# Phase 1 of the decoder layer: moving the normalised-row transposes and the hT copy one group ahead, with the ACT, DVE and PE steps reordered to match

A Trainium2 kernel in raw Bass, reviewed for correctness before it was run.

## The reference

~~~python
import numpy as np
import jax
import jax.numpy as jnp
def _softmax(x, axis=-1):
    return jax.nn.softmax(x, axis=axis)
def _gelu(x):
    return jax.nn.gelu(x, approximate=True)
def _silu(x):
    return jax.nn.silu(x)
def _sigmoid(x):
    return jax.nn.sigmoid(x)
def _layernorm(x, axis=-1, eps=1e-05):
    m = jnp.mean(x, axis=axis, keepdims=True)
    v = jnp.var(x, axis=axis, keepdims=True)
    return (x - m) / jnp.sqrt(v + eps)
def _scatter_add(tgt, idx, src, axis=0):
    return tgt.at[idx].add(src)
def _segment_sum(src, seg, n):
    return jax.ops.segment_sum(src, seg, n)
kernel_name = 'mk_decoder_postln_d1_seqx_r8_2612d7'
def setup_inputs(seed: int=0):
    np.random.seed(seed)
    _w = jnp.asarray
    def _rec_inputs():
        import jax
        import jax.numpy as jnp
        _rk = jax.random.key(seed)
        x = -0.0002928 + 1 * jax.random.normal(jax.random.fold_in(_rk, 1), (128, 64, 128), jnp.float32)
        _lenS = 64 - jax.random.randint(jax.random.fold_in(_rk, 7), (128,), 0, max(1, 64 // 4) + 1, jnp.int32)
        _lenS2 = 64 - jax.random.randint(jax.random.fold_in(_rk, 8), (128,), 0, max(1, 64 // 4) + 1, jnp.int32)
        _ctx_1024P = jax.random.normal(jax.random.fold_in(_rk, 11), (128, 16, 128), jnp.float32)
        _ctx_1024c = jax.random.dirichlet(jax.random.fold_in(_rk, 511), 0.3 * jnp.ones((16,), jnp.float32), (128, 64))
        _ctx_1024t = jnp.einsum('bsk,bkd->bsd', _ctx_1024c, _ctx_1024P)
        _ctx_1024t = _ctx_1024t * jax.lax.rsqrt(jnp.mean(jnp.square(_ctx_1024t)) + 1e-12) * 0.953939
        ctx_1024 = -1.39393e-06 + 0.999914 * (_ctx_1024t + 0.3 * jax.random.normal(jax.random.fold_in(_rk, 611), (128, 64, 128), jnp.float32))
        _validS = jnp.arange(64)[None, :] < _lenS[:, None]
        _validS2 = jnp.arange(64)[None, :] < _lenS2[:, None]
        _causal = jnp.tril(jnp.ones((64, 64), dtype=bool))
        mask_BxS2_ik0 = jnp.where(jnp.broadcast_to(_validS2[:, :], (128, 64)), 0, 1).astype(jnp.int32)
        return (x, ctx_1024, mask_BxS2_ik0)
    x, ctx_1024, mask_BxS2_ik0 = _rec_inputs()
    def _L0_attn_setup():
        import jax, jax.numpy as jnp
        import numpy as np
        D_MODEL, N_HEADS, D_FF = (128, 16, 512)
        SCALE = 0.1
        NUM_BITS = 8
        LEVELS = 1 << NUM_BITS
        HALF = LEVELS // 2
        MAX_EXP = 4
        EPS = 1e-05
        def pow2_weight(key, shape, max_exp=MAX_EXP):
            k1, k2 = jax.random.split(key)
            sign = jax.random.randint(k1, shape, -1, 2).astype(jnp.float32)
            e = jax.random.randint(k2, shape, max_exp, max_exp + 4).astype(jnp.float32)
            return sign * jnp.exp2(-e)
        def _layernorm(x, g, b):
            mu = jnp.mean(x, axis=-1, keepdims=True)
            var = jnp.var(x, axis=-1, keepdims=True)
            return (x - mu) * jax.lax.rsqrt(var + EPS) * g + b
        def _lookup_act(x):
            grid = (jnp.arange(LEVELS, dtype=jnp.float32) - HALF) * SCALE
            table = jax.nn.gelu(grid)
            idx = jnp.clip(jnp.round(x / SCALE).astype(jnp.int32) + HALF, 0, LEVELS - 1)
            return table[idx]
        def _linear_attention(x, wq, wk, wv, wo):
            B, S, D = x.shape
            H, Dh = (N_HEADS, D // N_HEADS)
            q = (x @ wq).reshape(B, S, H, Dh)
            k = (x @ wk).reshape(B, S, H, Dh)
            v = (x @ wv).reshape(B, S, H, Dh)
            phi_q = jax.nn.elu(q) + 1.0
            phi_k = jax.nn.elu(k) + 1.0
            kv = jnp.einsum('bshd,bshe->bhde', phi_k, v)
            z = jnp.sum(phi_k, axis=1)
            num = jnp.einsum('bshd,bhde->bshe', phi_q, kv)
            den = jnp.einsum('bshd,bhd->bsh', phi_q, z)[..., None] + 1e-06
            out = (num / den).reshape(B, S, D)
            return out @ wo
        key = jax.random.key(seed)
        ks = jax.random.split(key, 8)
        x = jax.random.normal(ks[0], (4, 256, D_MODEL), dtype=jnp.float32)
        return {'x': x, 'ln1_g': jnp.ones((D_MODEL,), jnp.float32), 'ln1_b': jnp.zeros((D_MODEL,), jnp.float32), 'wq': pow2_weight(ks[1], (D_MODEL, D_MODEL)), 'wk': pow2_weight(ks[2], (D_MODEL, D_MODEL)), 'wv': pow2_weight(ks[3], (D_MODEL, D_MODEL)), 'wo': pow2_weight(ks[4], (D_MODEL, D_MODEL)), 'ln2_g': jnp.ones((D_MODEL,), jnp.float32), 'ln2_b': jnp.zeros((D_MODEL,), jnp.float32), 'w1': pow2_weight(ks[5], (D_MODEL, D_FF)), 'w2': pow2_weight(ks[6], (D_FF, D_MODEL))}
    _L0_attn_all = _L0_attn_setup()
    _L0_attn_in = {k: v for k, v in _L0_attn_all.items() if k in ('ln1_g', 'ln1_b', 'wq', 'wk', 'wv', 'wo', 'ln2_g', 'ln2_b', 'w1', 'w2')}
    del _L0_attn_all
    def _L0_xattn_setup():
        import jax, jax.numpy as jnp
        import numpy as np
        B, S, D, H = (2, 256, 128, 16)
        DK = D // H
        SQRT_DK = DK ** 0.5
        NEG = -1000000000.0
        key = jax.random.key(seed)
        ks = jax.random.split(key, 7)
        scale = 1.0 / np.sqrt(D)
        return {'x': jax.random.normal(ks[0], (B, S, D), jnp.float32), 'encoder_output': jax.random.normal(ks[1], (B, S, D), jnp.float32), 'mask': jax.random.randint(ks[2], (B, S), 0, 2, jnp.int32), 'WQ': jax.random.normal(ks[3], (D, D), jnp.float32) * scale, 'WK': jax.random.normal(ks[4], (D, D), jnp.float32) * scale, 'WV': jax.random.normal(ks[5], (D, D), jnp.float32) * scale, 'WO': jax.random.normal(ks[6], (D, D), jnp.float32) * scale}
    _L0_xattn_all = _L0_xattn_setup()
    _L0_xattn_in = {k: v for k, v in _L0_xattn_all.items() if k in ('WQ', 'WK', 'WV', 'WO')}
    del _L0_xattn_all
    def _L0_ffn_setup():
        import jax, jax.numpy as jnp
        import numpy as np
        E = 8
        K = 2
        D = 128
        B, N = (4, 512)
        DC = 64
        key = jax.random.key(seed)
        ks = jax.random.split(key, 6)
        x = jax.random.normal(ks[0], (B, N, D), jnp.float32)
        cond = jax.random.normal(ks[1], (B, N, DC), jnp.float32)
        mask = jnp.ones((B, N), jnp.float32)
        W_shared = jax.random.normal(ks[2], (D, D), jnp.float32) * 0.02
        W_expert = jax.random.normal(ks[3], (D, D), jnp.float32) * 0.02
        W_gate = jax.random.normal(ks[4], (D, E - 1), jnp.float32) * 0.02
        bias = jnp.zeros((D,), jnp.float32)
        return dict(x=x, cond=cond, mask=mask, W_shared=W_shared, W_expert=W_expert, W_gate=W_gate, bias=bias)
    _L0_ffn_all = _L0_ffn_setup()
    _L0_ffn_in = {k: v for k, v in _L0_ffn_all.items() if k in ('cond', 'mask', 'W_shared', 'W_expert', 'W_gate', 'bias')}
    del _L0_ffn_all
    return {'x': x, 'ctx_1024': ctx_1024, 'mask_BxS2_ik0': mask_BxS2_ik0, 'L0_attn_ln1_g': _L0_attn_in['ln1_g'], 'L0_attn_ln1_b': _L0_attn_in['ln1_b'], 'L0_attn_wq': _L0_attn_in['wq'], 'L0_attn_wk': _L0_attn_in['wk'], 'L0_attn_wv': _L0_attn_in['wv'], 'L0_attn_wo': _L0_attn_in['wo'], 'L0_attn_ln2_g': _L0_attn_in['ln2_g'], 'L0_attn_ln2_b': _L0_attn_in['ln2_b'], 'L0_attn_w1': _L0_attn_in['w1'], 'L0_attn_w2': _L0_attn_in['w2'], 'L0_xattn_WQ': _L0_xattn_in['WQ'], 'L0_xattn_WK': _L0_xattn_in['WK'], 'L0_xattn_WV': _L0_xattn_in['WV'], 'L0_xattn_WO': _L0_xattn_in['WO'], 'L0_ffn_cond': _L0_ffn_in['cond'], 'L0_ffn_mask': _L0_ffn_in['mask'], 'L0_ffn_W_shared': _L0_ffn_in['W_shared'], 'L0_ffn_W_expert': _L0_ffn_in['W_expert'], 'L0_ffn_W_gate': _L0_ffn_in['W_gate'], 'L0_ffn_bias': _L0_ffn_in['bias']}
def reference(x, ctx_1024, mask_BxS2_ik0, L0_attn_ln1_g, L0_attn_ln1_b, L0_attn_wq, L0_attn_wk, L0_attn_wv, L0_attn_wo, L0_attn_ln2_g, L0_attn_ln2_b, L0_attn_w1, L0_attn_w2, L0_xattn_WQ, L0_xattn_WK, L0_xattn_WV, L0_xattn_WO, L0_ffn_cond, L0_ffn_mask, L0_ffn_W_shared, L0_ffn_W_expert, L0_ffn_W_gate, L0_ffn_bias):
    import jax
    import jax.numpy as jnp
    def _L0_attn_ref(x, ln1_g, ln1_b, wq, wk, wv, wo, ln2_g, ln2_b, w1, w2):
        import jax, jax.numpy as jnp
        import numpy as np
        D_MODEL, N_HEADS, D_FF = (128, 16, 512)
        SCALE = 0.1
        NUM_BITS = 8
        LEVELS = 1 << NUM_BITS
        HALF = LEVELS // 2
        MAX_EXP = 4
        EPS = 1e-05
        def pow2_weight(key, shape, max_exp=MAX_EXP):
            k1, k2 = jax.random.split(key)
            sign = jax.random.randint(k1, shape, -1, 2).astype(jnp.float32)
            e = jax.random.randint(k2, shape, max_exp, max_exp + 4).astype(jnp.float32)
            return sign * jnp.exp2(-e)
        def _layernorm(x, g, b):
            mu = jnp.mean(x, axis=-1, keepdims=True)
            var = jnp.var(x, axis=-1, keepdims=True)
            return (x - mu) * jax.lax.rsqrt(var + EPS) * g + b
        def _lookup_act(x):
            grid = (jnp.arange(LEVELS, dtype=jnp.float32) - HALF) * SCALE
            table = jax.nn.gelu(grid)
            idx = jnp.clip(jnp.round(x / SCALE).astype(jnp.int32) + HALF, 0, LEVELS - 1)
            return table[idx]
        def _linear_attention(x, wq, wk, wv, wo):
            B, S, D = x.shape
            H, Dh = (N_HEADS, D // N_HEADS)
            q = (x @ wq).reshape(B, S, H, Dh)
            k = (x @ wk).reshape(B, S, H, Dh)
            v = (x @ wv).reshape(B, S, H, Dh)
            phi_q = jax.nn.elu(q) + 1.0
            phi_k = jax.nn.elu(k) + 1.0
            kv = jnp.einsum('bshd,bshe->bhde', phi_k, v)
            z = jnp.sum(phi_k, axis=1)
            num = jnp.einsum('bshd,bhde->bshe', phi_q, kv)
            den = jnp.einsum('bshd,bhd->bsh', phi_q, z)[..., None] + 1e-06
            out = (num / den).reshape(B, S, D)
            return out @ wo
        x = x + _linear_attention(_layernorm(x, ln1_g, ln1_b), wq, wk, wv, wo)
        h = _layernorm(x, ln2_g, ln2_b)
        x = x + _lookup_act(h @ w1) @ w2
        return x
    def _L0_xattn_ref(x, encoder_output, mask, WQ, WK, WV, WO):
        import jax, jax.numpy as jnp
        import numpy as np
        B, S, D, H = (2, 256, 128, 16)
        DK = D // H
        SQRT_DK = DK ** 0.5
        NEG = -1000000000.0
        b, s, d = x.shape
        q = (x @ WQ).reshape(b, s, H, DK).transpose(0, 2, 1, 3)
        k = (encoder_output @ WK).reshape(b, s, H, DK).transpose(0, 2, 1, 3)
        v = (encoder_output @ WV).reshape(b, s, H, DK).transpose(0, 2, 1, 3)
        scores = jnp.einsum('bhqd,bhkd->bhqk', q, k) / SQRT_DK
        future = jnp.triu(jnp.ones((s, s), jnp.int32), 1)
        m = mask[:, None, :, None] + future[None, None, :, :]
        scores = jnp.where(m != 0, NEG, scores)
        attn = jax.nn.softmax(scores, axis=-1)
        ctx = jnp.einsum('bhqk,bhkd->bqhd', attn, v).reshape(b, s, d)
        return ctx @ WO
    def _L0_ffn_ref(x, cond, mask, W_shared, W_expert, W_gate, bias):
        import jax, jax.numpy as jnp
        import numpy as np
        E = 8
        K = 2
        D = 128
        B, N = (4, 512)
        DC = 64
        b, n, d = x.shape
        T = b * n
        xf = x.reshape(T, d)
        scores = jax.nn.softmax(xf @ W_gate, axis=-1)
        expert_weights, _ = jax.lax.top_k(scores, K)
        expert_weights = expert_weights / expert_weights.sum(-1, keepdims=True)
        expert_indices = (jnp.arange(T * K) % E).reshape(T, K)
        te = expert_indices.reshape(-1)
        w = expert_weights.reshape(-1)
        capacity = K * T // E
        order = jnp.argsort(te, stable=True)
        sorted_e = te[order]
        hist = jnp.bincount(te, length=E)
        starts = jnp.concatenate([jnp.zeros((1,), hist.dtype), jnp.cumsum(hist)[:-1]])
        pos = jnp.arange(T * K) - starts[sorted_e]
        valid = pos < capacity
        dest = jnp.where(valid, sorted_e * capacity + pos, E * capacity)
        tok = order // K
        gathered = jnp.zeros((E * capacity + 1, d), x.dtype).at[dest].set(xf[tok])
        gathered = gathered[:-1]
        y = gathered @ W_expert.T
        contrib = w[order][:, None] * y[jnp.minimum(dest, E * capacity - 1)]
        moe_out = jnp.zeros((T, d), x.dtype).at[tok].add(jnp.where(valid[:, None], contrib, 0.0))
        shared = xf @ W_shared.T
        out = (shared + moe_out + bias).reshape(b, n, d)
        return out
    x = _layernorm(x + _L0_attn_ref(x, L0_attn_ln1_g, L0_attn_ln1_b, L0_attn_wq, L0_attn_wk, L0_attn_wv, L0_attn_wo, L0_attn_ln2_g, L0_attn_ln2_b, L0_attn_w1, L0_attn_w2), axis=-1)
    x = _layernorm(x + _L0_xattn_ref(x, ctx_1024, mask_BxS2_ik0, L0_xattn_WQ, L0_xattn_WK, L0_xattn_WV, L0_xattn_WO), axis=-1)
    x = _layernorm(x + _L0_ffn_ref(x, L0_ffn_cond, L0_ffn_mask, L0_ffn_W_shared, L0_ffn_W_expert, L0_ffn_W_gate, L0_ffn_bias), axis=-1)
    return x
_drawn_inputs = setup_inputs
def setup_inputs(seed=0):
    import zlib
    import numpy as np
    out = dict(_drawn_inputs(seed))
    spreads = {'L0_attn_ln1_g': (1.0, 0.6),
     'L0_attn_ln1_b': (0.0, 0.8),
     'L0_attn_ln2_g': (1.0, 0.6),
     'L0_attn_ln2_b': (0.0, 2.0),
     'L0_ffn_bias': (0.0, 0.1)}
    factors = {'L0_attn_wq': 8.0,
     'L0_attn_wk': 8.0,
     'L0_attn_wv': 6.595,
     'L0_attn_wo': 6.545,
     'L0_ffn_W_gate': 64.0}
    for name, (base, spread) in spreads.items():
        noise = np.random.default_rng([zlib.crc32(name.encode()), seed]).standard_normal(out[name].shape)
        drawn = base * np.exp(spread * noise) if base else spread * noise
        out[name] = jnp.asarray(drawn.astype(out[name].dtype))
    for name, factor in factors.items():
        out[name] = (out[name] * factor).astype(out[name].dtype)
    return out
~~~

## The kernel before

This version passed the check below.

Parts that the change does not touch are left out, as marked.

~~~python
from contextlib import ExitStack
import numpy as np
import concourse.bass as bass
from concourse import mybir
F32 = mybir.dt.float32
BF16 = mybir.dt.bfloat16
I32 = mybir.dt.int32
F32R = mybir.dt.float32r
ALU = mybir.AluOpType
ACT = mybir.ActivationFunctionType
AX = mybir.AxisListType
P = 128
B, S, D = 128, 64, 128
H = 16
DH = D // H
FF = 512
NF = FF // P
NT = B * S // P
TG = 4
NG = NT // TG
GW = TG * P
HV = DH + 1
HH = H // 2
FH = D // 2
HDMA = 5
KEXP = 4 * HH * TG * S
KDMA = 2 * HDMA * 16
NE = 7
TOPW = 8
EPS = 1e-5
DEN_EPS = 1e-6
LEVELS = 256
HALF = LEVELS // 2
QSTEP = 0.1
ROUND = 1.5 * 2.0 ** 23
NEG = -2.0 ** 32
LOWEST = -3.0e38
def decoder_layer(nc, x, ctx, mask, ln1_g, ln1_b, wq, wk, wv, wo, ln2_g, ln2_b, w1, w2,
                  xq, xk, xv, xo, w_shared_t, w_expert_t, w_gate, bias, out):
    es = ExitStack()
    def sb(name, shape, dt=F32):
        return es.enter_context(nc.sbuf_tensor(name, shape, dt))
    def pb(name, shape, dt=F32):
        return es.enter_context(nc.psum_tensor(name, shape, dt))
    def sem(name):
        return es.enter_context(nc.semaphore(name))
# ... lines 47 to 49 left out
    with es:
        X = sb("X", [P, NT, D])
# ... lines 52 to 104 left out
        ctx_in = [sb(f"ctx_in{i}", [P, TG, D]) for i in range(2)]
        y_in = xn
        yT = hT[0]
        cT = hT[1]
        q_bd = [sb(f"q_bd{i}", [P, 2, 2 * TG, P], F32R) for i in range(2)]
        k_sb = sb("k_sb", [P, 2, 2 * TG * S], F32R)
# ... lines 111 to 124 left out
        with ExitStack() as early_memory:
            X1 = early_memory.enter_context(nc.sbuf_tensor("X1", [P, NT, D], F32))
            arena = early_memory.enter_context(nc.sbuf_tensor("arena", [P, KEXP], F32))
        k_exp = [sb(f"k_exp{i}", [P, 4, HH, TG * S], F32R) for i in (1, 0)][::-1]
        used = 0
        def part(*shape):
            nonlocal used
            size = int(np.prod(shape))
            used += size
            flat = arena[:, used - size:used]
# ... lines 135 to 145 left out
        def bank(i):
            return pair[i // 2][:, i % 2, :]
        w1_loaded, w_loaded = sem("w1_loaded"), sem("w_loaded")
        x_loaded = [sem(f"x_loaded{i}") for i in range(2)]
        ctx_loaded = [sem(f"ctx_loaded{i}") for i in range(2)]
        out_stored = sem("out_stored")
        const_step, const_ready, const_dve = sem("const_step"), sem("const_ready"), sem("const_dve")
        passed = {e.engine: sem(f"passed_{n}") for n, e in
                  (("act", nc.scalar), ("dve", nc.vector), ("pool", nc.gpsimd), ("sp", nc.sync))}
        class Norm:
            def __init__(self, name):
                self.stats, self.mv, self.eps, self.rstd, self.offs, self.done = (
                    sem(f"{name}_{n}") for n in ("stats", "mv", "eps", "rstd", "offs", "done"))
        ln1, ln2, ln_a, ln_b, ln_c = (Norm(n) for n in ("ln1", "ln2", "ln_a", "ln_b", "ln_c"))
        xn_xposed, hT_ready = sem("xn_xposed"), sem("hT_ready")
        q_done, kv_done = sem("q_done"), sem("kv_done")
        expq_ready, expk_ready, v_ready = sem("expq_ready"), sem("expk_ready"), sem("v_ready")
        negq_ready, mink_ready = sem("negq_ready"), sem("mink_ready")
        phiq_ready, phik_ready = sem("phiq_ready"), sem("phik_ready")
        kvsum_done, kvm_ready, num_done = sem("kvsum_done"), sem("kvm_ready"), sem("num_done")
        den_ready, rec_ready, att_ready = sem("den_ready"), sem("rec_ready"), sem("att_ready")
        att_xposed, attT_ready, proj_done = sem("att_xposed"), sem("attT_ready"), sem("proj_done")
        projsb_ready = sem("projsb_ready")
        x1_ready, xs_ready = sem("x1_ready"), sem("xs_ready")
        h2_xposed, h2T_ready = sem("h2_xposed"), sem("h2T_ready")
# ... lines 171 to 193 left out
        def after(eng, semaphore, count):
            if not isinstance(count, int) or count > 0:
                eng.wait_ge(semaphore, count)
        def apart(eng):
            eng.sem_inc(passed[eng.engine])
        def early(s):
            return isinstance(s, int) and s < 0
        def next_phase(s):
            return s + 2 - NG if isinstance(s, int) and NG <= s + 2 < NG + 2 else None
        def pipeline(eng, step, first=-1, last=NG):
            for s in range(first, 2):
# ... lines 205 to 210 left out
        def exists(g):
            return not isinstance(g, int) or 0 <= g < NG
        def tiles(g):
            return bass.ds(g * TG, TG)
# ... lines 215 to 242 left out
        def ln_rows_act(act, ln, g, rows, outs, rstd, offs):
            act.wait_ge(ln.offs, g * 2 + 2)
            apart(act)
            for t in range(TG):
                last = nc.scalar.activation(outs(t), rows(t), ACT.Identity, bias=offs[:, t:t + 1],
                                            scale=rstd[:, t:t + 1])
            last.then_inc(ln.done, 1)
        def ln_rows(dve, ln, g, rows, outs, mv, rstd):
            dve.wait_ge(ln.rstd, g + 1)
            for t in range(TG):
                last = nc.vector.tensor_scalar(outs(t), rows(t), mv[:, t, 0:1], rstd[:, t:t + 1],
                                               ALU.subtract, ALU.mult)
            last.then_inc(ln.done, 1)
        weights1_sp = [(w_kv[:, 0:D], wk), (w_kv[:, D:2 * D], wv), (w_o[:, :], wo)]
        weights1_act = [(affine[:, 0:1], ln1_g), (affine[:, 1:2], ln1_b), (w_q[:, :], wq)]
        weights = [(affine[:, 2:3], ln2_g), (affine[:, 3:4], ln2_b), (w_1[:, :], w1),
                   (w_2[:, :, :], w2.rearrange("(f p) d -> p f d", p=P)),
                   (w_xq[:, :], xq), (w_xk[:, :], xk), (w_xv[:, :], xv), (w_xo[:, :], xo),
                   (w_moe[:, 0:D], w_shared_t), (w_moe[:, D:2 * D], w_expert_t),
                   (w_moe[:, 2 * D:], w_gate), (bias_bc[:, :], bias.partition_broadcast(P)),
                   (mask_i[:, :], mask)]
        PHASE1_WEIGHTS = 16 * (len(weights1_sp) + len(weights1_act))
        ALL_WEIGHTS = 16 * len(weights)
        @block.sync
        def _(sp):
# ... lines 268 to 272 left out
            def store(g):
                sp.wait_ge(ln_c.done, g + 1)
                sp.dma_start(out_tiles[:, tiles(g), :], X[:, tiles(g), :]).then_inc(out_stored, 16)
            load_x(0, 0)
            for dst, src in weights1_sp:
                sp.dma_start(dst, src).then_inc(w1_loaded, 16)
            load_x(1, 1)
            for dst, src in weights:
# ... lines 281 to 286 left out
            def spread_k(g, q):
                sp.wait_ge(klow_ready, g + 1)
                apart(sp)
                after(sp, s_done, g * TG - TG)
                if isinstance(g, int) and g < 2:
                    sp.wait_ge(zeroed, g + 1)
                for b in range(2):
# ... lines 294 to 311 left out
        def _(pool):
# ... lines 313 to 318 left out
            def deviation1(g, p):
                ln_deviation(pool, ln1, g, mv[p], veps, rstd[p])
            select = nc.gpsimd.affine_select
            nc.gpsimd.memset(minus_half[:, :], -0.5)
# ... lines 323 to 331 left out
            for i in range(2):
                const(nc.gpsimd.memset(v_ext[i][:, :, :, :], 0.0))
                for b in range(2):
                    half = v_ext[i][b * S:(b + 1) * S, :, b, :].rearrange("p t (h e) -> p t h e", e=HV)
                    const(nc.gpsimd.memset(half[:, :, :, DH:HV], 1.0))
                pool.sem_inc(const_ready)
                deviation1(i, i)
            const(nc.gpsimd.memset(causal[:, :, :], 0.0))
# ... lines 340 to 349 left out
            for i in range(2):
# ... lines 351 to 354 left out
                const(nc.gpsimd.memset(moe_e[i][:, :, D + NE:], LOWEST))
            pool.sem_inc(const_ready)
            def phase1(s, p):
                if exists(s + 2) and not early(s):
                    deviation1(s + 2, p)
                if next_phase(s) is not None:
                    ln_deviation(pool, ln2, next_phase(s), mv[p], veps, rstd[p])
                if exists(s - 2):
                    r = s - 2
                    pool.wait_ge(projsb_ready, r + 1)
                    apart(pool)
                    nc.gpsimd.tensor_tensor(X1[:, tiles(r), :], X[:, tiles(r), :],
# ... lines 367 to 371 left out
            def phase2(s, p):
                if exists(s + 2) and not early(s):
                    ln_deviation(pool, ln2, s + 2, mv[p], veps, rstd[p])
                if exists(s - 1):
                    after(pool, ln_a.done, s - 2)
                    ln_deviation(pool, ln_a, s - 1, mv_b, veps_b, rstd_b[1 - p])
                    ln_offset(pool, ln_a, s - 1, mv_b, negm_b, rstd_b[1 - p], offs_b[1 - p])
            def copy_y(g, p):
                pool.wait_ge(ln_a.done, g + 1)
                pool.wait_ge(h2_xposed, NG - 1 if isinstance(g, int) and g == 0 else NG)
                after(pool, y_xposed, g - 1)
                apart(pool)
# ... lines 384 to 395 left out
            def phase3(s, p):
                if exists(s + 2) and not early(s):
                    copy_y(s + 2, p)
                g, q = s + 1, 1 - p
# ... lines 400 to 408 left out
                if exists(s - 1):
                    r = s - 1
                    pool.wait_ge(ln_b.done, r + 1)
                    after(pool, moe_ready, r * TG)
                    for t in range(TG):
# ... lines 414 to 416 left out
                if exists(s - 2):
                    after(pool, ln_c.done, s - 2)
                    ln_deviation(pool, ln_c, s - 2, mv_c, veps_c, rstd_c)
                    ln_offset(pool, ln_c, s - 2, mv_c, negm_c, rstd_c, offs_c)
            pipeline(pool, phase1, last=NG + 1)
            for s in range(2):
                phase2(s, s)
                last = zero(k_exp[0], range(2 * s, 2 * s + 2))
            last.then_inc(zeroed, 1)
            pipeline(pool, phase2, first=2, last=NG - 2)
            copy_y(0, 0)
            copy_y(1, 1)
            phase2(NG - 1, 1)
            pool.wait_ge(w_loaded, ALL_WEIGHTS)
            phase3(-1, 1)
            phase2(NG, 0)
            pool.wait_ge(ln2.done, NG)
            zero(k_exp[1], range(4)).then_inc(zeroed, 1)
            pool.wait_ge(ln_a.done, NG)
            pipeline(pool, phase3, first=0, last=NG + 1)
        @block.scalar
        def _(act):
            for dst, src in weights1_act:
                act.dma_start(dst, src).then_inc(w1_loaded, 16)
            nc.scalar.preload_act_table(ACT.Exp)
            def phase1(s, p):
                g, q, r = s + 1, 1 - p, s - 1
                if exists(g):
                    if isinstance(g, int) and g == 0:
                        act.wait_ge(w1_loaded, PHASE1_WEIGHTS)
                        act.wait_ge(const_ready, 2)
                    act.wait_ge(xn_xposed, g + 1)
                    after(act, q_done, g - 1)
                    nc.scalar.activation(hT[q][:, :], bank(0), ACT.Identity, bias=affine[:, 1:2],
                                         scale=affine[:, 0:1]).then_inc(hT_ready, 1)
                if exists(s - 2):
                    act.wait_ge(proj_done, s - 1)
                    after(act, x1_ready, s - 2)
                    nc.scalar.activation(proj_sb[:, :, :].rearrange("p t d -> p (t d)"), bank(4),
                                         ACT.Copy).then_inc(projsb_ready, 1)
                if exists(r):
                    act.wait_ge(att_xposed, r + 1)
                    after(act, proj_done, r)
                    nc.scalar.activation(attT[:, :], bank(4), ACT.Copy).then_inc(attT_ready, 1)
                if exists(g):
                    act.wait_ge(kv_done, g + 1)
                    after(act, phiq_ready, g - 1)
                    kv = pair[3][:, :, :].rearrange("p a (t c) -> p (a t) c", c=2 * D)
                    nc.scalar.activation(expqk[q][:, 1, :].rearrange("p (t d) -> p t d", d=D),
                                         kv[:, :, 0:D], ACT.Exp).then_inc(expk_ready, 1)
                    after(act, kvsum_done, g * TG - TG)
                    for b in range(2):
                        rows = slice(b * S, (b + 1) * S)
                        last = nc.scalar.activation(
                            v_ext[q][rows, :, b, :].rearrange("p t (h e) -> p t h e", e=HV)[:, :, :, 0:DH],
                            kv[rows, :, D:2 * D].rearrange("p t (h e) -> p t h e", e=DH), ACT.Copy)
                    last.then_inc(v_ready, 1)
                    act.wait_ge(q_done, g + 1)
                    nc.scalar.activation(expqk[q][:, 0, :], bank(1), ACT.Relu, scale=-1.0)\
                        .then_inc(negq_ready, 1)
                    act.wait_ge(negq_ready, g + 1)
                    nc.scalar.activation(expqk[q][:, 0, :], expqk[q][:, 0, :], ACT.Exp,
                                         scale=-1.0).then_inc(expq_ready, 1)
            def round_up(s, f):
                k = s * NF + f
                act.wait_ge(up_done, k + 1)
                after(act, low_ready, k - 1)
                nc.scalar.activation(rnd[f % 2][:, :], bank(2 + f), ACT.Copy, bias=ROUND,
                                     scale=1.0 / QSTEP).then_inc(rnd_ready, 1)
            def gelu(s, p, f):
                act.wait_ge(lev_ready, s * NF + f + 1)
                nc.scalar.activation(gel[:, p, f, :], lev[f % 2][:, :], ACT.Gelu_apprx_tanh,
                                     scale=QSTEP).then_inc(gel_ready, 1)
            def phase2(s, p):
                g, q = s + 1, 1 - p
                if exists(s):
                    round_up(s, 0)
                    round_up(s, 1)
                    after(act, down_done, s - 1)
                    for f in range(2, NF):
                        round_up(s, f)
                        gelu(s, p, f - 2)
                if exists(s - 2):
                    o = s - 2
                    ln_rows_act(act, ln_a, o, lambda t: X[:, o * TG + t, :],
                                lambda t: X[:, o * TG + t, :], rstd_b[p], offs_b[p])
                if exists(g):
                    act.wait_ge(h2_xposed, g + 1)
                    after(act, up_done, g * NF - NF)
                    nc.scalar.activation(hT[q][:, :], bank(0), ACT.Identity, bias=affine[:, 3:4],
                                         scale=affine[:, 2:3]).then_inc(h2T_ready, 1)
                if exists(s):
                    gelu(s, p, NF - 2)
                    gelu(s, p, NF - 1)
            def probabilities(n, par):
                for half in range(2):
                    act.wait_ge(sub_ready, n * 2 + half + 1)
                    apart(act)
                    part = s_sub[par][:, 512 * half:512 * (half + 1)]
                    nc.scalar.activation(part, part, ACT.Exp, scale=row_scale[:, bass.ds(n, 1)])\
                        .then_inc(exp_ready, 1)
            def copy_pT(n, par):
                act.wait_ge(p_xposed, n + 1)
                after(act, pv_done, n - 1)
                nc.scalar.activation(pT[par], pair[par][:, :, :].rearrange("p a c -> p (a c)"),
                                     ACT.Copy).then_inc(pT_ready, 1)
            def phase3(s, p, slots=range(TG)):
                nxt, prev, q = s + 1, s - 1, 1 - p
                for t in slots:
                    if t == 0 and exists(nxt):
                        act.wait_ge(c_xposed, nxt + 1)
                        after(act, xv_done, nxt)
                        nc.scalar.activation(cT[:, :], bank(5), ACT.Copy).then_inc(cT_ready, 1)
                        act.wait_ge(y_xposed, nxt + 1)
                        after(act, xq_done, nxt)
                        nc.scalar.activation(yT[:, :], bank(4), ACT.Copy).then_inc(yT_ready, 1)
                    if exists(s):
                        copy_pT(s * TG + t, t % 2)
                    if t == 0 and exists(nxt):
                        act.wait_ge(xk_done, nxt + 1)
                        if exists(s):
                            act.wait_ge(kexp_ready, s + 1)
                            act.wait_ge(kexp_loaded[p], (s - p) * (KDMA // 2) + KDMA)
                        nc.scalar.activation(k_sb[:, 0, :], bank(5), ACT.Copy)\
                            .then_inc(khigh_ready, 1)
                    if t == 0 and exists(prev):
                        act.wait_ge(xatt_xposed, prev + 1)
                        after(act, xproj_done, prev)
                        nc.scalar.activation(attT[:, :], bank(6), ACT.Copy).then_inc(xattT_ready, 1)
                    if t == TG - 1 and exists(s - 2):
                        o = s - 2
# ... lines 548 to 551 left out
                    if t == 1 and exists(nxt):
                        act.wait_ge(xq_done, nxt + 1)
                        after(act, s_done, nxt * TG - TG)
                        for b in range(2):
                            rows = slice(b * S, (b + 1) * S)
                            last = nc.scalar.activation(
                                q_bd[q][rows, 0, :, rows],
                                bank(4)[rows, :].rearrange("p (n k) -> p n k", k=S), ACT.Copy)
                        last.then_inc(qhigh_ready, 1)
                    if t == 2 and exists(nxt):
                        after(act, pv_done, nxt * TG - TG)
                        act.wait_ge(xv_done, nxt + 1)
                        for h in range(2):
                            rows = slice(h * S, (h + 1) * S)
                            last = nc.scalar.activation(
                                v2[q][rows, :, :, h, 0:DH],
                                bank(4)[rows, :].rearrange("p (b i e) -> p b i e", i=HH, e=DH),
                                ACT.Copy)
                        last.then_inc(v2_ready, 1)
                    if t == 2 and exists(prev):
                        act.wait_ge(y2_xposed, prev + 1)
                        after(act, moe_done, prev * TG)
                        nc.scalar.activation(y2T[:, :], bank(6), ACT.Copy).then_inc(y2T_ready, 1)
                    if t == TG - 1 and exists(prev):
                        act.wait_ge(topd_ready, prev + 1)
# ... lines 577 to 583 left out
            phase1(NG, 0)
            phase1(NG + 1, 1)
            pipeline(act, phase2, first=0, last=NG - 1)
            nc.scalar.preload_act_table(ACT.Exp)
            act.wait_ge(const_dve, 3)
            act.wait_ge(const_ready, 3)
            phase3(-1, 1, slots=(0, 1))
            phase2(NG, 0)
            phase3(-1, 1, slots=range(2, TG))
            phase2(NG + 1, 1)
            act.wait_ge(down_done, NG)
            pipeline(act, phase3, first=0, last=NG + 1)
        @block.vector
        def _(dve):
            def statistics1(g, p):
                dve.wait_ge(x_loaded[p], (g - p) * 8 + 16)
                ln_statistics(dve, ln1, g, lambda t: X[:, g * TG + t, :], stats, mv[p],
                              ln1.done, g - 1)
            def rows1(g, p):
                after(dve, xn_xposed, g - 1)
                ln_rows(dve, ln1, g, lambda t: X[:, g * TG + t, :], lambda t: xn[p][:, t, :],
                        mv[p], rstd[p])
            for g in range(2):
                statistics1(g, g)
            for g in range(2):
                rows1(g, g)
            dve.wait_ge(const_ready, 1)
            def constants():
                dve.wait_ge(w_loaded, ALL_WEIGHTS)
                nc.vector.tensor_scalar(row_scale[:, :], mask_i[:, :], 0.0, float(DH) ** -0.5,
                                        ALU.is_equal, ALU.mult).then_inc(const_dve, 1)
                dve.wait_ge(const_ready, 3)
                nc.vector.tensor_copy(ident_bf[:, :], ident[:, :]).then_inc(const_dve, 1)
                nc.vector.tensor_copy(causal_bf[:, :], causal[:, :, :].rearrange("p h k -> p (h k)"))\
                    .then_inc(const_dve, 1)
            def statistics2(g, p):
                dve.wait_ge(x1_ready, g + 1)
                used = (ln1.done, NG - 1 + g) if isinstance(g, int) and g < 2 \
                    else (ln2.done, g - 1)
                ln_statistics(dve, ln2, g, lambda t: X1[:, g * TG + t, :], stats, mv[p], *used)
            def kv_sum(n, t):
                dve.wait_ge(kvsum_done, n + 1)
                after(dve, num_done, n - 1)
                nc.vector.tensor_tensor(
                    kv_m[t % 2][:, :, :],
                    bank(2 + t % 2)[:, 0:2 * H * HV].rearrange("p (b c) -> p b c", b=2),
                    head_mask[:, :, :].rearrange("p h e -> p (h e)").unsqueeze(1)
                    .broadcast_to([P, 2, H * HV]), ALU.mult).then_inc(kvm_ready, 1)
            def attend(s, p, half):
                k = s * 2 + half
                dve.wait_ge(num_done, k * 2 + 2)
                if half == 0:
                    after(dve, att_xposed, s - 1)
                src = bank(5)[:, 0:2 * H * HV].rearrange("p (c e) -> p c e", e=HV)
                nc.vector.tensor_scalar(den[:, :], src[:, :, DH], DEN_EPS, None, ALU.add)\
                    .then_inc(den_ready, 1)
                dve.wait_ge(den_ready, k + 1)
                nc.vector.reciprocal(rec[:, :], den[:, :]).then_inc(rec_ready, 1)
                dve.wait_ge(rec_ready, k + 1)
                nc.vector.tensor_tensor(
                    att[p][:, 2 * half:2 * half + 2, :].rearrange("p t (h e) -> p (t h) e", e=DH),
                    src[:, :, 0:DH], rec[:, :].unsqueeze(2).broadcast_to([P, 2 * H, DH]),
                    ALU.mult).then_inc(att_ready, 1)
            def phase1(s, p):
                g, q, r = s + 1, 1 - p, s - 2
                if exists(s):
                    kv_sum(s * TG, 0)
                    kv_sum(s * TG + 1, 1)
                if exists(s + 2) and not early(s):
                    statistics1(s + 2, p)
                if next_phase(s) is not None:
                    statistics2(next_phase(s), p)
                if exists(s):
                    kv_sum(s * TG + 2, 2)
                    attend(s, p, 0)
                    kv_sum(s * TG + 3, 3)
                if exists(s + 2) and not early(s):
                    rows1(s + 2, p)
                if exists(g):
                    dve.wait_ge(expk_ready, g + 1)
                    nc.vector.tensor_scalar(expqk[q][:, 1, :], expqk[q][:, 1, :], 1.0, None, ALU.min)\
                        .then_inc(mink_ready, 1)
                if exists(s):
                    attend(s, p, 1)
                if exists(g):
                    dve.wait_ge(mink_ready, g + 1)
                    dve.wait_ge(v_ready, g + 1)
                    kv = pair[3][:, :, :].rearrange("p a (t c) -> p (a t) c", c=2 * D)
                    nc.vector.scalar_tensor_tensor(
                        phi_k[q][:, :, :], kv[:, :, 0:D], 1.0,
                        expqk[q][:, 1, :].rearrange("p (t d) -> p t d", d=D), ALU.add, ALU.max)\
                        .then_inc(phik_ready, 1)
                    dve.wait_ge(expq_ready, g + 1)
                    after(dve, num_done, g * TG - TG)
                    nc.vector.scalar_tensor_tensor(phi_q[q][:, :], bank(1), 1.0, expqk[q][:, 0, :],
                                                   ALU.add, ALU.max).then_inc(phiq_ready, 1)
            def quantise(k, f):
                dve.wait_ge(rnd_ready, k + 1)
                after(dve, gel_ready, k - 1)
                nc.vector.tensor_scalar(lev[f % 2][:, :], rnd[f % 2][:, :], ROUND, -float(HALF),
                                        ALU.subtract, ALU.max).then_inc(low_ready, 1)
                dve.wait_ge(low_ready, k + 1)
                nc.vector.tensor_scalar(lev[f % 2][:, :], lev[f % 2][:, :], HALF - 1.0, None,
                                        ALU.min).then_inc(lev_ready, 1)
            def phase2(s, p):
                g, q, r = s + 1, 1 - p, s - 1
                if exists(s):
                    for f in range(NF // 2):
                        quantise(s * NF + f, f)
                if exists(g):
                    after(dve, h2_xposed, g - 1)
                    ln_rows(dve, ln2, g, lambda t: X1[:, g * TG + t, :], lambda t: xn[q][:, t, :],
                            mv[q], rstd[q])
                if exists(s):
                    for f in range(NF // 2, NF):
                        quantise(s * NF + f, f)
                if exists(s + 2) and not early(s):
                    statistics2(s + 2, p)
                if exists(r):
# ... lines 703 to 710 left out
            def xattend(n, p, t):
# ... lines 712 to 714 left out
                dve.wait_ge(xrec_ready, n + 1)
                nc.vector.tensor_tensor(att[p][:, t, :].rearrange("p (h e) -> p h e", e=DH),
                                        src[:, :, 0:DH],
                                        rec[:, 0:H].unsqueeze(2).broadcast_to([P, H, DH]),
# ... lines 719 to 791 left out
            def phase3(s, p, slots=range(TG)):
                prev, old, q = s - 1, s - 2, 1 - p
                for t in slots:
# ... lines 795 to 799 left out
                    if t == 3 and exists(prev):
                        dve.wait_ge(y2b_ready, prev + 1)
                        after(dve, ln_c.done, prev - 1)
                        for u in range(2):
                            collect(prev * TG + u, u, q)
                    if exists(s) if t < TG - 1 else exists(s + 1):
                        shift(s * TG + t + 1, (t + 1) % 2)
                    if t == 1 and exists(prev):
# ... lines 808 to 812 left out
                        ln_statistics(dve, ln_b, prev, lambda t: X[:, prev * TG + t, :],
                                      stats_b, mv_b, ln_b.done, prev)
                    if t == 2 and exists(old):
                        mixture(old, p)
# ... lines 817 to 844 left out
        def _(pe):
            pe.wait_ge(w1_loaded, PHASE1_WEIGHTS)
            pe.wait_ge(const_ready, 1)
            def transposes(src, dst, done):
                for t in range(TG):
                    last = nc.tensor.transpose(dst[:, P * t:P * (t + 1)], src[:, t, :], ident[:, :])
                last.then_inc(done, 1)
            def kv_products(s, p, t):
                n = s * TG + t
                if t == 0:
                    pe.wait_ge(phik_ready, s + 1)
                    pe.wait_ge(v_ready, s + 1)
                after(pe, kvm_ready, n - 1)
                nc.tensor.matmul(bank(2 + t % 2)[:, 0:2 * H * HV], phi_k[p][:, t, :],
                                 v_ext[p][:, t, :, :].rearrange("p b c -> p (b c)"),
                                 start=True, stop=True).then_inc(kvsum_done, 1)
            def numerators(s, p, t):
                pe.wait_ge(kvm_ready, s * TG + t + 1)
                if t == 0:
                    pe.wait_ge(phiq_ready, s + 1)
                if t % 2 == 0:
                    after(pe, att_ready, s * 2 + t // 2)
                for b in range(2):
                    last = nc.tensor.matmul(
                        bank(5)[b * S:(b + 1) * S, H * HV * (t % 2):H * HV * (t % 2 + 1)],
                        phi_q[p][:, P * t + b * S:P * t + (b + 1) * S], kv_m[t % 2][:, b, :],
                        start=True, stop=True)
                last.then_inc(num_done, 1)
            def phase1(s, p):
                g, q, r = s + 1, 1 - p, s - 1
                if exists(s):
                    kv_products(s, p, 0)
                    kv_products(s, p, 1)
                if exists(g):
                    pe.wait_ge(ln1.done, g + 1)
                    after(pe, hT_ready, g)
                    transposes(xn[q], bank(0), xn_xposed)
                if exists(s):
                    numerators(s, p, 0)
                    kv_products(s, p, 2)
                    numerators(s, p, 1)
                if exists(r):
                    pe.wait_ge(att_ready, r * 2 + 2)
                    after(pe, projsb_ready, r)
                    transposes(att[q], bank(4), att_xposed)
                if exists(s):
                    kv_products(s, p, 3)
                if exists(g):
                    pe.wait_ge(hT_ready, g + 1)
                    after(pe, phik_ready, g)
                    for t in range(TG):
                        last = nc.tensor.matmul(
                            pair[3][:, t // 2, 2 * D * (t % 2):2 * D * (t % 2 + 1)],
                            hT[q][:, P * t:P * (t + 1)], w_kv[:, :], start=True, stop=True)
                    last.then_inc(kv_done, 1)
                if exists(s):
                    numerators(s, p, 2)
                    numerators(s, p, 3)
                if exists(g):
                    after(pe, phiq_ready, g)
                    nc.tensor.matmul(bank(1), w_q[:, :], hT[q][:, :], start=True, stop=True)\
                        .then_inc(q_done, 1)
                if exists(r):
                    pe.wait_ge(attT_ready, r + 1)
                    for t in range(TG):
                        last = nc.tensor.matmul(bank(4)[:, P * t:P * (t + 1)],
                                                attT[:, P * t:P * (t + 1)], w_o[:, :],
                                                start=True, stop=True)
                    last.then_inc(proj_done, 1)
            def up(s, p, f):
                after(pe, rnd_ready, s * NF - NF + f + 1)
                nc.tensor.matmul(bank(2 + f), w_1[:, P * f:P * (f + 1)], hT[p][:, :],
                                 start=True, stop=True).then_inc(up_done, 1)
            def phase2(s, p, blocks=range(NF)):
                g, q, r = s + 1, 1 - p, s - 1
                if exists(s):
                    pe.wait_ge(h2T_ready, s + 1)
                    for f in blocks:
                        if isinstance(s, int) and s == 0 and f == 2:
                            pe.wait_ge(projsb_ready, NG)
                        up(s, p, f)
                for t in range(TG):
                    if t == 2 and exists(g):
                        pe.wait_ge(ln2.done, g + 1)
                        after(pe, h2T_ready, g)
                        transposes(xn[q], bank(0), h2_xposed)
                    if exists(r):
                        if t == 0:
# ... lines 933 to 962 left out
            def weigh_values(n, t, p):
# ... lines 964 to 972 left out
                last.then_inc(pv_done, 1)
            def project_qk(src, w, dst, done):
                for half in range(2):
                    for b in range(2):
                        last = nc.tensor.matmul(
# ... lines 978 to 980 left out
                            start=True, stop=True)
                last.then_inc(done, 1)
            def project_v():
                for u in range(2 * TG):
# ... lines 985 to 993 left out
            def phase3(s, p, slots=range(TG)):
                g, q, r = s + 1, 1 - p, s - 1
                for t in slots:
# ... lines 997 to 1015 left out
                    if t == 1 and exists(r):
                        pe.wait_ge(xattT_ready, r + 1)
                        for u in range(TG):
                            last = nc.tensor.matmul(bank(6)[:, P * u:P * (u + 1)],
                                                    attT[:, P * u:P * (u + 1)], w_xo[:, :],
                                                    start=True, stop=True)
                        last.then_inc(xproj_done, 1)
# ... lines 1023 to 1035 left out
                    if t == 0 and exists(r):
                        pe.wait_ge(xatt_ready, r * TG + TG)
                        after(pe, moe_ready, s * TG - TG)
                        transposes(att[q], bank(6), xatt_xposed)
                    if t == 1 and exists(g):
                        pe.wait_ge(yT_ready, g + 1)
# ... lines 1042 to 1046 left out
                    if t == 2 and exists(r):
                        pe.wait_ge(ln_b.done, r + 1)
                        transposes(y2, bank(6), y2_xposed)
                    if t == 3 and exists(r):
# ... lines 1051 to 1061 left out
            phase1(NG, 0)
            pe.wait_ge(att_ready, 2 * NG)
            phase2(0, 0, blocks=(2, 3))
            pipeline(pe, phase2, first=1, last=NG - 1)
            pe.wait_ge(rnd_ready, NF * NG)
            pe.wait_ge(const_ready, 3)
            pe.wait_ge(const_dve, 3)
            phase3(-1, 1, slots=(0, 1))
# ... lines 1070 to 1073 left out
_ORDER = ["x", "ctx_1024", "mask_BxS2_ik0", "L0_attn_ln1_g", "L0_attn_ln1_b", "L0_attn_wq",
# ... lines 1075 to 1077 left out
def kernel(**inputs):
# ... lines 1079 to 1093 left out
    for n in _ORDER:
        v = np.ascontiguousarray(a[n])
        arrays[f"in_{n}"] = v
        args.append(nc.dram_tensor(f"in_{n}", v.shape, mybir.dt.from_np(v.dtype),
                                   kind="ExternalInput").ap())
    args.append(nc.dram_tensor("out_rows", (tokens, width), F32, kind="ExternalOutput").ap())
# ... lines 1100 to 1103 left out
~~~

## The change

The change takes the transpose of the layer-normed rows and the scaled copy into `hT` off the critical path of phase 1. Group 0 is prepared in a prologue, and step `s` then prepares group `s + 2` at its end, so the key/value projection of group `s + 1` can start as soon as the step begins. PE issues `kv_done` before the numerators. ACT evacuates keys and values before `attT`, and DVE computes `rows1(s + 2)` after `phi_k`. The arithmetic and the semaphores stay the same.

~~~diff
--- before.py
+++ after.py
@@ -438,27 +438,23 @@
         def _(act):
             for dst, src in weights1_act:
                 act.dma_start(dst, src).then_inc(w1_loaded, 16)
             nc.scalar.preload_act_table(ACT.Exp)
+            def rows_h(g, p):
+                act.wait_ge(xn_xposed, g + 1)
+                after(act, q_done, g - 1)
+                nc.scalar.activation(hT[p][:, :], bank(0), ACT.Identity, bias=affine[:, 1:2],
+                                     scale=affine[:, 0:1]).then_inc(hT_ready, 1)
+            act.wait_ge(w1_loaded, PHASE1_WEIGHTS)
+            act.wait_ge(const_ready, 2)
+            rows_h(0, 0)
             def phase1(s, p):
                 g, q, r = s + 1, 1 - p, s - 1
-                if exists(g):
-                    if isinstance(g, int) and g == 0:
-                        act.wait_ge(w1_loaded, PHASE1_WEIGHTS)
-                        act.wait_ge(const_ready, 2)
-                    act.wait_ge(xn_xposed, g + 1)
-                    after(act, q_done, g - 1)
-                    nc.scalar.activation(hT[q][:, :], bank(0), ACT.Identity, bias=affine[:, 1:2],
-                                         scale=affine[:, 0:1]).then_inc(hT_ready, 1)
                 if exists(s - 2):
                     act.wait_ge(proj_done, s - 1)
                     after(act, x1_ready, s - 2)
                     nc.scalar.activation(proj_sb[:, :, :].rearrange("p t d -> p (t d)"), bank(4),
                                          ACT.Copy).then_inc(projsb_ready, 1)
-                if exists(r):
-                    act.wait_ge(att_xposed, r + 1)
-                    after(act, proj_done, r)
-                    nc.scalar.activation(attT[:, :], bank(4), ACT.Copy).then_inc(attT_ready, 1)
                 if exists(g):
                     act.wait_ge(kv_done, g + 1)
                     after(act, phiq_ready, g - 1)
                     kv = pair[3][:, :, :].rearrange("p a (t c) -> p (a t) c", c=2 * D)
@@ -470,14 +466,21 @@
                         last = nc.scalar.activation(
                             v_ext[q][rows, :, b, :].rearrange("p t (h e) -> p t h e", e=HV)[:, :, :, 0:DH],
                             kv[rows, :, D:2 * D].rearrange("p t (h e) -> p t h e", e=DH), ACT.Copy)
                     last.then_inc(v_ready, 1)
+                if exists(r):
+                    act.wait_ge(att_xposed, r + 1)
+                    after(act, proj_done, r)
+                    nc.scalar.activation(attT[:, :], bank(4), ACT.Copy).then_inc(attT_ready, 1)
+                if exists(g):
                     act.wait_ge(q_done, g + 1)
                     nc.scalar.activation(expqk[q][:, 0, :], bank(1), ACT.Relu, scale=-1.0)\
                         .then_inc(negq_ready, 1)
                     act.wait_ge(negq_ready, g + 1)
                     nc.scalar.activation(expqk[q][:, 0, :], expqk[q][:, 0, :], ACT.Exp,
                                          scale=-1.0).then_inc(expq_ready, 1)
+                if exists(s + 2):
+                    rows_h(s + 2, p)
             def round_up(s, f):
                 k = s * NF + f
                 act.wait_ge(up_done, k + 1)
                 after(act, low_ready, k - 1)
@@ -604,10 +607,10 @@
                 ln_rows(dve, ln1, g, lambda t: X[:, g * TG + t, :], lambda t: xn[p][:, t, :],
                         mv[p], rstd[p])
             for g in range(2):
                 statistics1(g, g)
-            for g in range(2):
-                rows1(g, g)
+            rows1(0, 0)
+            rows1(1, 1)
             dve.wait_ge(const_ready, 1)
             def constants():
                 dve.wait_ge(w_loaded, ALL_WEIGHTS)
                 nc.vector.tensor_scalar(row_scale[:, :], mask_i[:, :], 0.0, float(DH) ** -0.5,
@@ -656,10 +659,8 @@
                 if exists(s):
                     kv_sum(s * TG + 2, 2)
                     attend(s, p, 0)
                     kv_sum(s * TG + 3, 3)
-                if exists(s + 2) and not early(s):
-                    rows1(s + 2, p)
                 if exists(g):
                     dve.wait_ge(expk_ready, g + 1)
                     nc.vector.tensor_scalar(expqk[q][:, 1, :], expqk[q][:, 1, :], 1.0, None, ALU.min)\
                         .then_inc(mink_ready, 1)
@@ -672,8 +673,11 @@
                     nc.vector.scalar_tensor_tensor(
                         phi_k[q][:, :, :], kv[:, :, 0:D], 1.0,
                         expqk[q][:, 1, :].rearrange("p (t d) -> p t d", d=D), ALU.add, ALU.max)\
                         .then_inc(phik_ready, 1)
+                if exists(s + 2) and not early(s):
+                    rows1(s + 2, p)
+                if exists(g):
                     dve.wait_ge(expq_ready, g + 1)
                     after(dve, num_done, g * TG - TG)
                     nc.vector.scalar_tensor_tensor(phi_q[q][:, :], bank(1), 1.0, expqk[q][:, 0, :],
                                                    ALU.add, ALU.max).then_inc(phiq_ready, 1)
@@ -869,27 +873,18 @@
                         bank(5)[b * S:(b + 1) * S, H * HV * (t % 2):H * HV * (t % 2 + 1)],
                         phi_q[p][:, P * t + b * S:P * t + (b + 1) * S], kv_m[t % 2][:, b, :],
                         start=True, stop=True)
                 last.then_inc(num_done, 1)
+            def xpose_rows(g, p):
+                pe.wait_ge(ln1.done, g + 1)
+                after(pe, hT_ready, g)
+                transposes(xn[p], bank(0), xn_xposed)
+            xpose_rows(0, 0)
             def phase1(s, p):
                 g, q, r = s + 1, 1 - p, s - 1
                 if exists(s):
                     kv_products(s, p, 0)
                     kv_products(s, p, 1)
-                if exists(g):
-                    pe.wait_ge(ln1.done, g + 1)
-                    after(pe, hT_ready, g)
-                    transposes(xn[q], bank(0), xn_xposed)
-                if exists(s):
-                    numerators(s, p, 0)
-                    kv_products(s, p, 2)
-                    numerators(s, p, 1)
-                if exists(r):
-                    pe.wait_ge(att_ready, r * 2 + 2)
-                    after(pe, projsb_ready, r)
-                    transposes(att[q], bank(4), att_xposed)
-                if exists(s):
-                    kv_products(s, p, 3)
                 if exists(g):
                     pe.wait_ge(hT_ready, g + 1)
                     after(pe, phik_ready, g)
                     for t in range(TG):
@@ -897,14 +892,25 @@
                             pair[3][:, t // 2, 2 * D * (t % 2):2 * D * (t % 2 + 1)],
                             hT[q][:, P * t:P * (t + 1)], w_kv[:, :], start=True, stop=True)
                     last.then_inc(kv_done, 1)
                 if exists(s):
-                    numerators(s, p, 2)
-                    numerators(s, p, 3)
+                    numerators(s, p, 0)
+                    kv_products(s, p, 2)
+                    numerators(s, p, 1)
                 if exists(g):
                     after(pe, phiq_ready, g)
                     nc.tensor.matmul(bank(1), w_q[:, :], hT[q][:, :], start=True, stop=True)\
                         .then_inc(q_done, 1)
+                if exists(r):
+                    pe.wait_ge(att_ready, r * 2 + 2)
+                    after(pe, projsb_ready, r)
+                    transposes(att[q], bank(4), att_xposed)
+                if exists(s):
+                    kv_products(s, p, 3)
+                    numerators(s, p, 2)
+                    numerators(s, p, 3)
+                if exists(s + 2):
+                    xpose_rows(s + 2, p)
                 if exists(r):
                     pe.wait_ge(attT_ready, r + 1)
                     for t in range(TG):
                         last = nc.tensor.matmul(bank(4)[:, P * t:P * (t + 1)],
~~~

## The check

The check is the build for the chip, then a run in the instruction-level simulator with its race detector on. The run must end, and the outputs must be finite and agree with the reference within bounds. The ways it can end:

A. it passes
B. a data race: two accesses to the same memory (SBUF, PSUM or DRAM) that nothing orders, a PSUM bank conflict among them
C. a semaphore race: a wait that different increments can meet, or an increment or clear that is not ordered with a wait and can change what the wait sees
D. deadlock or hang: instructions wait on each other for ever, whether the build finds the cycle, the simulator stops, or the run times out
E. NaN or inf turns up in an output or on the way
F. wrong values: finite, but they differ from the reference by more than the check allows
G. a read of memory that was never written or still holds another tile's data, or an access out of bounds
H. the build refuses the kernel: no space, an operand or instruction that the hardware rules do not allow, or a check of the builder such as low-precision accumulation
I. the chip stops the program with an error

## The review, before the run

NG is 16 and parity is `s % 2`. The body of `pipeline` is not shown. The phases that use both `s + 2` and `s - 2` imply that the dynamic trips cover s = 2..13.

**Coverage of groups.** PE runs `xpose_rows(0, 0)` and then `xpose_rows(s + 2, p)` from s = -1 (group 1, p = 1) to s = 13 (group 15). ACT's `rows_h` covers the same groups. Neither has the `early` test, and neither needs it, because only group 0 is in the prologue. DVE keeps `not early(s)`, because `rows1(0, 0)` and `rows1(1, 1)` are both in its prologue. Each of `ln1.done`, `xn_xposed` and `hT_ready` gets exactly 16 increments.

**Bank 0.** PE writes group g after `after(pe, hT_ready, g)`, so ACT has read group g-1. ACT reads after `xn_xposed >= g + 1`. Safe.

**hT.** `rows_h(g)` overwrites the buffer of g-2 after `q_done >= g - 1`. The q matmul follows the kv matmuls on PE, so both readers are done. The kv matmul waits `hT_ready >= g + 1`, and the q matmul follows it.

**xn.** `rows1(g)` waits `xn_xposed >= g - 1`, and PE waits `ln1.done >= g + 1`. Safe.

**mv and rstd.** `statistics1(g)` still waits `ln1.done >= g - 1`. `rows1(s + 2)` still precedes `statistics1(s + 3)` on DVE.

**pair[3], now written earlier.** The kv matmul for s+1 waits `phik_ready >= s + 1`. `phi_k(s)` itself waited for `v_ready` and, through `mink_ready`, for `expk_ready`. All readers are therefore finished.

**Bank 1.** The q matmul waits `phiq_ready >= g`, and that instruction waited for `expq_ready`. Safe.

**Bank 4.** The att transposes wait `projsb_ready >= r`. The projection waits `attT_ready >= r + 1`, and the attT overwrite waits `proj_done >= r`. Safe.

**Banks 2, 3, 5, kv_m, v_ext, expqk.** Their explicit waits are unchanged, and their producers keep their relative order.

**Deadlock, the place that deserves the least trust.** One step s, traced:
- PE's kv matmul needs `hT_ready >= s + 2`, which comes from the end of ACT's step s-1.
- ACT `expk`/`v` needs that kv matmul. DVE `mink` and `phi_k` need ACT.
- PE's att transposes need `projsb_ready >= s - 1`, set by ACT's first action of step s. That needs `proj_done >= s - 1` from the end of PE's step s-1.
- PE's numerators 2 and 3 need `kv_sum` and `attend(s, p, 0)`, both before `mink` on DVE.
- PE's `xpose_rows(s + 2)` needs DVE's `rows1(s + 2)`. That follows `attend(s, p, 1)` and `phi_k`, neither of which needs anything PE issues after `numerators(s, p, 3)`.
- PE's projection after it needs `attT`, which ACT issues before `rows_h`.
- ACT's `rows_h(s + 2)` needs only that transpose and `q_done >= s + 1`.
- DVE's `rows1` does not need `expq_ready`.

No edge returns, so there is no cycle. At s = -1, PE goes from `hT_ready >= 1` through kv and q to `xpose_rows(1, 1)`, with ln1 group 1 already produced by DVE's prologue. At s = 0, the kv matmul needs `hT_ready >= 2`, given by `rows_h(1, 1)`.

**Boundary to phase 2.** `after(dve, h2_xposed, g - 1)` gives no wait for groups 0 and 1. However, DVE in step 14 waited for `expk_ready >= 16`, which follows all 16 row transposes. ACT had `q_done >= 16` before reusing `hT`. PE had `hT_ready >= 16` before reusing bank 0. Pool zeroes the arena only after `projsb_ready` reaches 16.

**Startup constants.** ACT still waits `PHASE1_WEIGHTS` and `const_ready >= 2` before its first affine read and first `v_ext` write. PE waits `const_ready >= 1` before using `ident`.

**Numerics, shapes and build.** The instructions and operands are the same in another order. `kv`, `q`, `r` and `last` remain in scope.

The remaining risk lies in omitted lines, chiefly the exact phase 1 to phase 2 splice and the loop bounds.

A 93%, B 2%, C 1%, D 2%, E 0.3%, F 0.7%, G 0.5%, H 0.4%, I 0.1%

Forecast: A

## The result

The version passed the check.

## Which parts matter

Each of these was run through the same check:

- the change without its part at lines 457 to 474 (from `if exists(r):`) of the kernel before: passed the check

## Why

The change moves instructions between steps but keeps their waits. It holds because, in the printed lines, no early producer waits for work that itself waits on that producer, and because the old buffer guards still name the right group.

**PE and DVE around `xpose_rows(s + 2, p)`.** In step s, PE issues `numerators(s, p, 3)` and then `xpose_rows(s + 2, p)`, which waits `pe.wait_ge(ln1.done, g + 1)`. DVE raises that count in `rows1(s + 2, p)`, placed after `attend(s, p, 1)` and `phi_k`. `attend(s, p, 1)` waits `num_done` for numerators 2 and 3, which PE has already issued. Had `xpose_rows` stood before those numerators, PE would wait for DVE while DVE waited for a later PE instruction. That slip was not run.

**ACT's `rows_h(s + 2, p)`.** It waits for that transpose, which waits for `rows1`. On DVE, `rows1` follows `mink` and `phi_k`, which need `expk_ready` and `v_ready` from ACT. ACT issues both earlier in the step, so nothing waits backwards. Putting `rows_h` ahead of the key and value evacuation would close a cycle (not run).

**Bank 0 and `hT`.** `after(pe, hT_ready, g)` lets PE overwrite bank 0 only when ACT has read the previous group. In step s this is `hT_ready >= s + 2`, which the key/value matmul of that step has already waited for. `after(act, q_done, g - 1)` in `rows_h(s + 2)` means `q_done >= s + 1`, so both readers of group s in `hT[p]` are done.

**`xn` and `pair[3]`.** `rows1(s + 2)` waits `xn_xposed >= s + 1`, which covers the transposes of group s. The earlier key/value matmul waits `after(pe, phik_ready, g)`. `phi_k` itself waited for `v_ready` and, through `mink_ready`, for `expk_ready`, so all readers of the bank pair have finished.

**Counts at the start.** PE and ACT do group 0 in a prologue and group 1 at s = -1, so their tests have no `not early(s)`. DVE keeps that test, since its prologue does groups 0 and 1. Copying `not early(s)` to PE and ACT would leave group 1 undone, and PE's step 0 would wait for `hT_ready >= 2` without end (not run).

**Counts at the end.** `exists` is always true for a runtime s. The earlier DVE code already used `exists(s + 2)` in its phase 1. If all engines share `pipeline`'s runtime bounds, the new PE and ACT uses are bounded like it.

**The moved `attT` copy.** The run with this part left out also passed, so its later position is not needed to pass the check. With the copy first, ACT waits for PE's att transposes of step s. Those follow the first two numerators and the q matmul. Their inputs are earlier-step ACT and DVE work, `projsb_ready` from ACT's first action of the step, and `kv_sum` on DVE. None needs the evacuation that ACT would issue after the copy.

The runs do not show whether the reordering saves time. They do not test the other parts of the change separately. The body of `pipeline` and the splice into phase 2 rest on the pass alone where their lines are not printed.

## On a chip

The simulator pass does not establish the timing on a chip, nor any gain from the new order; no chip run is shown. By the Trainium skill's page "PSUM — Partial Sum Buffer", engines that meet in one bank and quadrant raise an error; in the printed code the moved uses of bank 0, bank 4 and `pair[3]` are handed over by semaphores fired by the instructions that write and read those banks.

## The review in hindsight

The forecast was right, and the deciding step was the deadlock trace: "That follows `attend(s, p, 1)` and `phi_k`, neither of which needs anything PE issues after `numerators(s, p, 3)`." It set the new wait on `ln1.done` against the code order of both engines, where a reordering of this kind is most easily broken.

The count of groups was also useful. It explained why PE and ACT need no `early` test while DVE keeps it, and it gave exactly 16 increments for each of `ln1.done`, `xn_xposed` and `hT_ready`.

The review noted that `attT` comes before `rows_h` on ACT but did not ask whether its move behind the key and value evacuation mattered. The run without that move passed, so it was free to stay where it was. This is a small omission and did not affect the forecast.

## What to carry to other kernels

When work is pulled one group ahead across engines, write each engine's new order for one step. Check that every wait names an instruction the other engine issues without first needing something the waiting engine issues after that wait. Then recount the prologue, first and last steps per engine, since their guards may rightly differ. A moved block may be free to sit elsewhere: here the `attT` copy passed in both positions.
